# A change to a kernel

A Trainium2 kernel in raw Bass. Each change is traced through the code before it is run; then its result is given, and at the end why.

## The inputs

From the reference program:

~~~python
kernel_name = 'mk_xattn_ffn_d2_seqx_r4_0d2c97'
~~~

The reference program's inputs, by name, type and shape:

~~~text
x: float32 [4, 512, 256]
ctx_768: float32 [4, 1601, 192]
mask_BxS_bf1: bool [4, 512]
mask_BxS2_bf1: bool [4, 1601]
L0_xattn_Wq: float32 [256, 256]
L0_xattn_bq: float32 [256]
L0_xattn_Wk: float32 [192, 256]
L0_xattn_bk: float32 [256]
L0_xattn_Wv: float32 [192, 256]
L0_xattn_bv: float32 [256]
L0_xattn_Wo: float32 [256, 256]
L0_xattn_bo: float32 [256]
L0_ffn_Wg: float32 [256, 8]
L0_ffn_W11: float32 [8, 256, 512]
L0_ffn_W12: float32 [8, 256, 512]
L0_ffn_W2: float32 [8, 512, 256]
L1_xattn_Wq: float32 [256, 128]
L1_xattn_Wk: float32 [192, 128]
L1_xattn_Wv: float32 [192, 256]
L1_xattn_W_film_in: float32 [256, 512]
L1_xattn_b_film_in: float32 [512]
L1_xattn_W_film_out: float32 [256, 512]
L1_xattn_b_film_out: float32 [512]
L1_xattn_g_norm_in: float32 [256]
L1_xattn_b_norm_in: float32 [256]
L1_xattn_g_norm_out: float32 [256]
L1_xattn_b_norm_out: float32 [256]
L1_xattn_g_ffn: float32 [256]
L1_xattn_b_ffn: float32 [256]
L1_xattn_W1: float32 [256, 1024]
L1_xattn_b1: float32 [1024]
L1_xattn_W2: float32 [1024, 256]
L1_xattn_b2: float32 [256]
L1_xattn_log_dt: float32 [256]
L1_xattn_A_re: float32 [256, 64]
L1_xattn_A_im: float32 [256, 64]
L1_xattn_C_re: float32 [256, 64]
L1_xattn_C_im: float32 [256, 64]
L1_xattn_D_skip: float32 [256]
L1_xattn_mod_gate: float32 []
L1_ffn_Wq: float32 [16, 64, 256]
L1_ffn_Wk: float32 [16, 64, 256]
L1_ffn_Wv: float32 [8, 64, 256]
L1_ffn_Ws: float32 [16, 8, 256]
L1_ffn_Wd: float32 [16, 8, 256]
L1_ffn_Wo: float32 [8, 256, 64]
~~~

## The kernel

This version passes the check below. Parts that the changes do not touch are left out, as marked.

~~~python
from contextlib import ExitStack
import numpy as np
import concourse.bass as bass
from concourse import mybir
F32 = mybir.dt.float32
BF16 = mybir.dt.bfloat16
U8 = mybir.dt.uint8
I32 = mybir.dt.int32
ALU = mybir.AluOpType
ACT = mybir.ActivationFunctionType
AX = mybir.AxisListType
P = 128
NBATCH, SEQ, DIM = 4, 512, 256
QUARTER = 32
TILES = SEQ // P
DCH = DIM // P
GKEYS, DCTX = 1601, 192
# ... lines 18 to 20 left out
COLS = [(c, min(512, GKEYS - c)) for c in range(0, GKEYS, 512)]
# ... lines 22 to 28 left out
NEXP, INNER = 8, 512
ICH = INNER // P
H1, D1, TOPK = 4, 32, 32
# ... lines 32 to 48 left out
def program(nc, a, dbg=None):
    ctx = ExitStack()
    with ctx:
# ... lines 52 to 59 left out
        xt = sb("xt", [P, TILES, DIM])
        xn = sb("xn", [P, TILES, DIM])
        xnT = sb("xnT", [P, DCH, SEQ])
# ... lines 63 to 70 left out
        wg = sb("wg", [P, DCH, NEXP])
        wq1 = sb("wq1", [P, DCH, H1 * D1])
# ... lines 73 to 76 left out
        norm_g = sb("norm_g", [P, 3, DIM])
        norm_b = sb("norm_b", [P, 3, DIM])
# ... lines 79 to 85 left out
        ident = sb("ident", [P, P])
# ... lines 87 to 119 left out
        ps = ctx.enter_context(nc.psum_tensor("ps", [P, 8, 512], F32))
# ... lines 121 to 158 left out
        gl = at(o, [TILES, NEXP]); o += 32
# ... lines 160 to 173 left out
        q1z = at(o, [H1, SEQ]); o += H1 * SEQ
# ... lines 175 to 279 left out
        xn_ready = sem("xn_ready")
        xT_done = sem("xT_done")
        xT_ready = sem("xT_ready")
# ... lines 283 to 309 left out
        x1_ready = sem("x1_ready")
        gl_done = sem("gl_done")
# ... lines 312 to 316 left out
        fused_ready = sem("fused_ready")
        down_done = sem("down_done")
        down_read = sem("down_read")
        c_done = sem("c_done")
        c_ready = sem("c_ready")
        q1_clear = sem("q1_clear")
        q1_done = sem("q1_done")
        q1_ready = sem("q1_ready")
# ... lines 325 to 390 left out
        def _(sp):
# ... lines 392 to 416 left out
            const(wg[:, :, :], a["wg"].rearrange("(c p) n -> p c n", p=P))
            const(wq1[:, :, :], a["wq1"].rearrange("(c p) n -> p c n", p=P))
# ... lines 419 to 423 left out
            for i in range(3):
                bcast(norm_g[:, i, :], a["norm_g"][i])
                bcast(norm_b[:, i, :], a["norm_b"][i])
# ... lines 427 to 435 left out
            with sp.Fori(0, NBATCH) as b:
                sp.wait_ge(in_xn, TILES * b + TILES + 1)
                sp.dma_start(x[:, :, :], a["x"][b + 1].rearrange("(t p) d -> p t d", p=P)).then_inc(in_x, 16)
                sp.wait_ge(in_k_done, DCH * len(COLS) * (b + 1) + 1)
# ... lines 440 to 452 left out
            with sp.Fori(0, NBATCH) as b:
# ... lines 454 to 456 left out
                for g in range(4):
                    hs = slice(4 * g, 4 * g + 4)
                    rows = slice(4 * g * D0, (4 * g + 4) * D0)
                    for i, part in enumerate(SPLIT_K):
                        sp.dma_start(k_stack[i * D0:(i + 1) * D0, hs, :],
                                     k_spill[b, part, rows].rearrange("(h d) k -> d h k", d=D0)).then_inc(stacked[g], 16)
                    for i, part in enumerate(SPLIT_Q):
                        sp.dma_start(q_stack[i * D0:(i + 1) * D0, hs, :],
                                     q_spill[b, part, rows].rearrange("(h d) k -> d h k", d=D0)).then_inc(stacked[g], 16)
                for e in range(NEXP):
# ... lines 467 to 475 left out
                sp.wait_ge(down_done, TILES * NEXP)
# ... lines 477 to 503 left out
        def mix_values(eng, g, tmp, link):
            hs = slice(4 * g * D2, (4 * g + 4) * D2)
# ... lines 506 to 508 left out
            for e in range(E2):
# ... lines 510 to 512 left out
                if e:
                    link(eng.tensor_tensor(v2[:, :, hs], v2[:, :, hs], tmp, ALU.add))
# ... lines 515 to 517 left out
        def _(pool):
# ... lines 519 to 538 left out
            with pool.Fori(0, NBATCH) as b:
                vpad = v0.rearrange("p k (h w) -> p k h w", w=V0W)
                G.memset(v0[P // 2:P, KCH - 1, :], 0.0).then_inc(v0_pads, 1)
                pool.wait_ge(v0_pads, 1)
                G.memset(vpad[:, 0:KCH - 1, :, D0 + 1:V0W], 0.0).then_inc(v0_pads, 1)
                G.memset(vpad[:, 0:KCH - 1, :, D0:D0 + 1], 1.0).then_inc(v0_pads, 1)
                pool.wait_ge(v0_pads, 3)
# ... lines 546 to 553 stand in the diff
                    if h:
                        mean = p_mean[:, t % 2, 0:GKEYS]
                        pool.wait_ge(p1_scaled, n + 1)
                        if n > 1:
                            pool.wait_ge(p1_added, n - 1 - t)
                        G.tensor_tensor(mean, mean, probs1[:, n % 3, 0:GKEYS], ALU.add).then_inc(p1_added, 1)
# ... lines 560 to 574 left out
                def link(ins):
                    steps[0] += 1
                    ins.then_inc(p_step, 1)
                    pool.wait_ge(p_step, steps[0])
# ... lines 579 to 582 left out
        def attn_turned(act, A, t):
            if t >= 1:
                act.wait_ge(ctx_half, DCH * t)
            for j in range(4):
                act.wait_ge(aT_done, 4 * t + j + 1)
                k0, k1 = 4 * j, min(4 * j + 4, KCH)
                if k1 == KCH and KW[-1] < P:
                    A(attnT[0:KW[-1], KCH - 1, :], ps[0:KW[-1], 4 + j, (KCH - 1 - k0) * P:(KCH - k0) * P],
                      ACT.Copy).then_inc(aT_ready, 1)
                    k1 -= 1
                if k1 > k0:
                    A(attnT[:, k0:k1, :], ps[:, 4 + j, 0:(k1 - k0) * P].rearrange("p (k q) -> p k q", q=P),
                      ACT.Copy).then_inc(aT_ready, 1)
        @block.scalar
        def _(act):
# ... lines 598 to 604 left out
            A(s_t[9], s_t[9], ACT.Sin, scale=RAD, bias=quarter[:, 0:1]).then_inc(setup_a, 1)
            A(s_t[10], s_t[10], ACT.Sin, scale=RAD).then_inc(setup_a, 1)
            act.wait_ge(setup_v, 4)
            A(s_y, s_y, ACT.Sin, scale=RAD, bias=phase[:, 1:2]).then_inc(setup_a, 1)
            A(s_x, s_x, ACT.Sin, scale=RAD, bias=phase[:, 0:1]).then_inc(setup_a, 1)
            act.wait_ge(setup_v, 5)
            kw = k_w.rearrange("p a b -> p (a b)")
            A(kw, kw, ACT.Sin, scale=RAD, bias=phase[:, 0:1]).then_inc(setup_a, 1)
# ... lines 613 to 623 left out
            with act.Fori(0, NBATCH) as b:
                for c in range(DCH):
                    act.wait_ge(in_xT_done, DCH * b + c + 1 + 1)
                    A(xnT[:, c, :], ps[:, 4 + c, :], ACT.Copy).then_inc(in_xT_ready, 1)
# ... lines 628 to 632 left out
                for g in range(DCH):
                    A(q_f[:, g, :], ps[:, 6 + g, :], ACT.Identity, bias=bq0[:, g:g + 1], scale=D0 ** -0.5)
                    ins = A(q_p[:, 0, g, :], ps[:, 6 + g, :], ACT.Identity, bias=bq0[:, g:g + 1], scale=D0 ** -0.5)
                ins.then_inc(in_q_read, 1)
                n = 0
                for g in range(DCH):
                    for c0, w in COLS:
                        act.wait_ge(in_k_done, DCH * len(COLS) * b + n + 2)
# ... lines 641 to 645 left out
                    A(k_p[:, 1, g, 0:GKEYS], k_r[:, g, :], ACT.Copy).then_inc(in_k_mid, 1)
# ... lines 647 to 656 left out
            def attend_general():
# ... lines 658 to 660 left out
                for h in range(H0):
                    for k in range(KCH):
# ... lines 663 to 665 left out
                        if h >= 1 and k == 2:
# ... lines 667 to 669 left out
                            A(o_part[:, (h - 1) % 2, :], ps[:, 4 + (h - 1) % 2, :], ACT.Copy).then_inc(o0_ready, 1)
                act.wait_ge(pv0_done, H0 * KCH)
                act.wait_ge(o0_turned, H0 - 2)
                A(o_part[:, (H0 - 1) % 2, :], ps[:, 4 + (H0 - 1) % 2, :], ACT.Copy).then_inc(o0_ready, 1)
            with act.Fori(0, NBATCH) as b:
                n_ln = [0]
                n_xT = [0]
                def deviation_of(t):
                    n_ln[0] += 1
                    act.wait_ge(ln_var, n_ln[0])
                    A(ln_std[:, t:t + 1], ln_mv[:, t, 1:2], ACT.Sqrt, bias=eps[:, 0:1]).then_inc(ln_dev, 1)
                def deviation():
                    n_ln[0] += TILES
                    act.wait_ge(ln_var, n_ln[0])
                    A(ln_std[:, :], ln_mv[:, :, 1], ACT.Sqrt, bias=eps[:, 0:1]).then_inc(ln_dev, 1)
                def turned():
                    for c in range(DCH):
                        n_xT[0] += 1
                        act.wait_ge(xT_done, n_xT[0])
                        A(xnT[:, c, :], ps[:, 4 + c, :], ACT.Copy).then_inc(xT_ready, 1)
                with act.If(use_general != 0):
                    attend_general()
                with act.Else():
                    attend_bounded()
                turned()
# ... lines 695 to 706 stand in the diff
                    act.wait_ge(gv_done, n + 1)
# ... lines 708 to 720 stand in the diff
                        act.wait_ge(w1_ready, n - 3)
                    if n == 3:
                        act.wait_ge(c_done, len(COLS) + KCH)
                    A(s_sb[n % 4][:, 0:GKEYS], wide(0, GKEYS), ACT.Copy).then_inc(s1_ready, 1)
                def context_out(t):
                    act.wait_ge(ctx_half, DCH * (t + 1))
                    A(c_tT[:, :, t * P:(t + 1) * P], ps[:, 4, 0:DCH * P].rearrange("p (c q) -> p c q", q=P), ACT.Copy).then_inc(ctx_ready, 1)
# ... lines 728 to 732 left out
                def scale_head(n):
                    t = n // H1
                    act.wait_ge(p1_kept, n + 1)
                    act.wait_ge(w1_ready, n + 1)
                    if n % H1 == 0 and t >= 2:
                        act.wait_ge(aT_done, 4 * (t - 1))
                    p = probs1[:, n % 3, 0:GKEYS]
# ... lines 740 to 745 stand in the diff
                    act.wait_ge(top_ready, n + 1)
                    if n >= 3:
                        probs_used(n - 3)
                    bias = stat1[:, n % 3, NEG:NEG + 1]
                    A(probs1[:, n % 3, 0:GKEYS], s_sb[n % 4][:, 0:GKEYS], ACT.Exp, bias=bias).then_inc(e1_ready, 1)
                    act.wait_ge(count_done, n + 1)
                    A(kept_by_col[0:1, :], ps[0:1, 7, 3 * P:4 * P], ACT.Copy, accum_out=kept[0:1, n:n + 1]).then_inc(count_ready, 1)
# ... lines 753 to 756 left out
                    if n % H1 == 2 and n > H1:
                        attn_turned(act, A, n // H1 - 1)
                    if n % H1 == 0 and n > H1:
                        context_out(n // H1 - 2)
# ... lines 761 to 767 stand in the diff
                for i in range(HCH):
                    act.wait_ge(h_done, i + 1)
                    A(hid[:, i, :], ps[:, i % 4, :], ACT.Gelu, bias=b1[:, i:i + 1]).then_inc(h_ready, 1)
                for t in range(TILES):
                    deviation_of(t)
                    deviation_of(t)
                turned()
                for t in range(TILES):
                    act.wait_ge(pv_done, t + 1)
                    A(proj_v[:, t, :], ps[:, t, :], ACT.Copy).then_inc(pv_ready, 1)
# ... lines 778 to 780 left out
                for i in range(H2 // 2):
                    act.wait_ge(qk2_done, 2 * i + 1)
                    for j in range(2):
                        r = slice(j * D2, (j + 1) * D2)
                        ins = A(q2z[r, 2 * i + j, :], ps[r, (2 * i) % 4, :], ACT.Copy, scale=D2 ** -0.5)
                    ins.then_inc(qk2_ready, 1)
                    act.wait_ge(qk2_done, 2 * i + 2)
                    A(kT2[:, i, :], ps[:, (2 * i + 1) % 4, :], ACT.Copy).then_inc(qk2_ready, 1)
                for n in range(NG + 2):
                    if n >= 2:
# ... lines 791 to 794 left out
                        A(pT2[:, m % 2, :], ps[:, 2 + m % 2, :], ACT.Copy).then_inc(p2T_ready, 1)
# ... lines 796 to 802 left out
                for t in range(TILES):
# ... lines 804 to 806 left out
                    A(zT[:, t % 2, :], ps[:, t % 2, :], ACT.Copy).then_inc(zT_ready, 1)
                end_of_batch(act, b)
        @block.tensor
        def _(pe):
            mm, tr = nc.tensor.matmul, nc.tensor.transpose
            pe.wait_ge(setup_v, 7)
            for g in range(DIM // 4):
                ins = mm(ps[:, g // 8, (g % 8) * 4 * LA:(g % 8 + 1) * 4 * LA], k_w[:, 4 * g:4 * g + 4, :].rearrange("p d b -> p (d b)"),
# ... lines 815 to 817 left out
            for j in range(FCH):
                for c in range(SEQ // P):
                    ins = mm(ps[:, 2 + j // 2, (j % 2) * DIM:(j % 2 + 1) * DIM], dft_s[:, c, j * P:(j + 1) * P], k_time[:, c, :],
# ... lines 821 to 826 left out
            def in_turn(n):
                pe.wait_ge(in_xn, TILES * n + 1)
                for c in range(DCH):
                    for t in range(TILES):
                        ins = tr(ps[:, 4 + c, t * P:(t + 1) * P], xn[:, t, c * P:(c + 1) * P], ident[:, :])
                    ins.then_inc(in_xT_done, 1)
            in_turn(1)
            with pe.Fori(0, NBATCH) as b:
                pe.wait_ge(in_xT_ready, DCH * b + DCH)
                for g in range(DCH):
                    for c in range(DCH):
                        ins = mm(ps[:, 6 + g, :], wq0[:, c, g * P:(g + 1) * P], xnT[:, c, :], start=(c == 0), stop=(c == DCH - 1))
# ... lines 839 to 841 left out
                for g in range(DCH):
                    if g:
                        pe.wait_ge(in_k_read, DCH * b + g)
                    for c0, w in COLS:
                        for c in range(CTXCH):
                            ins = mm(ps[:, n % 4, 0:w], wk0[:, c, g * P:(g + 1) * P], ctxT[:, c, c0:c0 + w],
# ... lines 848 to 852 left out
                for g in range(DCH):
                    for j in range(P // QUARTER):
                        ins = mm(ps[QUARTER * j:QUARTER * (j + 1), 6, :], head_sum_w[:, g, :], q_sq[:, g, :], start=(g == 0), stop=(g == DCH - 1))
                ins.then_inc(in_norms_done, 1)
                pe.wait_ge(in_squares, 2 * b + 2 + 1)
                for g in range(DCH):
                    for j, (c0, w) in enumerate(COLS):
                        ins = mm(ps[QUARTER * j:QUARTER * (j + 1), 7, 0:w], head_sum_w[:, g, :], k_sq[:, g, c0:c0 + w],
# ... lines 861 to 866 left out
            mm(ps[0:1, 7, 0:1], bounded[:, :], ones[:, :], start=True, stop=True).then_inc(bounds_done, 1)
            pe.wait_ge(path_known, 1)
            use_general = pe.value_load(general[0:1, 0:1], min_val=0, max_val=1)
            def attend_bounded():
                NCK = H0 * KCH
                def pair(m):
                    if m >= 2:
                        pe.wait_ge(pair_probs, m - 1)
                    for i in range(2):
# ... lines 876 to 879 left out
                        ins = mm(ps[:, 2 * (m % 2) + i, :], k_stack[0:NSPLIT, h, k * P:(k + 1) * P], q_stack[0:NSPLIT, h, :],
                                 start=True, stop=True)
                    ins.then_inc(pair_scores, 1)
                def group(g):
                    pe.wait_ge(pair_probs, 2 * g + 2)
                    for n in range(4 * g, 4 * g + 4):
# ... lines 886 to 889 left out
                        ins = mm(ps[32 * j:32 * j + 32, 4 + h % 2, :], v0[:, k, h * V0W:(h + 1) * V0W], probs0[:, n % 8, :],
                                 start=(k < 4), stop=(k >= KCH - 4))
                    ins.then_inc(group_values, 1)
                def turn(h):
                    pe.wait_ge(head_out, h + 1)
                    if h >= 2:
                        pe.wait_ge(attn0_ready, h - 1)
                    for t in range(TILES):
                        ins = mm(ps[:, 6 + h % 2, t * V0W:(t + 1) * V0W], o_part[:, h % 2, t * P:(t + 1) * P],
                                 fold[:, :], start=True, stop=True)
                    ins.then_inc(head_turned, 1)
                pair(0)
                pair(1)
                turned = 0
                for g in range(NCK // 4):
# ... lines 905 to 908 left out
                    if 4 * (g - 1) >= KCH * (turned + 1):
                        turn(turned)
                        turned += 1
                for h in range(turned, H0):
                    turn(h)
            def attend_general():
                for g in range(4):
                    pe.wait_ge(stacked[g], 32 * NSPLIT // D0)
                for n in range(H0 * TILES):
# ... lines 918 to 920 left out
                    for j, (c0, w) in enumerate(COLS):
                        ins = mm(ps[:, 4 * (n % 2) + j, 0:w], q_stack[0:NSPLIT, h, t * P:(t + 1) * P],
# ... lines 923 to 925 left out
                for t in range(TILES):
                    ins = tr(ps[0:H0, 0, t * P:(t + 1) * P], neg_max[:, t, :], ident[:, :])
# ... lines 928 to 930 left out
                def value_product(n):
# ... lines 932 to 936 left out
                    mm(ps[32 * j:32 * j + 32, 4 + h % 2, :], v0[0:KW[k], k, h * V0W:(h + 1) * V0W], probs0[0:KW[k], n % 4, :],
                       start=(k < 4), stop=(k >= KCH - 4)).then_inc(pv0_done, 1)
                def turn_head(h):
# ... lines 940 to 942 left out
                    for t in range(TILES):
                        ins = mm(ps[:, 7, (h % 4) * P + t * V0W:(h % 4) * P + (t + 1) * V0W], o_part[:, h % 2, t * P:(t + 1) * P],
# ... lines 945 to 948 left out
                for n in range(NCK + LAG):
                    if n < NCK:
                        h, k = n // KCH, n % KCH
                        if k == 0:
                            if h >= 1:
                                pe.wait_ge(low_ready, h)
                            mm(ps[:, 6, :], max_rows[:, :], q_stack[:, h, :], start=True, stop=True).then_inc(low_done, 1)
                        if n >= 4:
                            pe.wait_ge(t0_clipped, n - 3)
                        mm(ps[0:KW[k], n % 4, :], k_stack[:, h, k * P:k * P + KW[k]], q_stack[:, h, :],
# ... lines 959 to 964 left out
            with pe.Fori(0, NBATCH) as b:
                n_xT = [0]
                n_src = [0]
                def turn(src, ready=None):
                    for t in range(TILES):
                        if ready is not None:
                            pe.wait_ge(xn_ready, ready * TILES + t + 1)
                        for c in range(DCH):
                            ins = tr(ps[:, 4 + c, t * P:(t + 1) * P], src[:, t, c * P:(c + 1) * P], ident[:, :])
                            if t == TILES - 1:
                                ins.then_inc(xT_done, 1)
                    n_xT[0] += DCH
                pe.wait_ge(ctx_loaded, 16 * b + 16)
                for k in range(KCH):
                    if k >= 4:
                        pe.wait_ge(v0_ready, k - 3)
                    for c in range(CTXCH):
                        ins = mm(ps[0:KW[k], k % 4, 0:DIM], ctxT[:, c, k * P:k * P + KW[k]], wv0[:, c, :],
# ... lines 983 to 990 left out
                turn(attn0)
                pe.wait_ge(xT_ready, n_xT[0])
                for t in range(TILES):
                    for c in range(DCH):
                        ins = mm(ps[:, t, 0:DIM], xnT[:, c, t * P:(t + 1) * P], wo0[:, c, :], start=(c == 0), stop=(c == DCH - 1))
                    ins.then_inc(y0_done, 1)
                for n in range(len(COLS) + KCH):
                    if n >= 2:
                        pe.wait_ge(c_ready, n - 1)
                    for c in range(CTXCH):
                        if n < len(COLS):
                            c0, w = COLS[n]
                            ins = mm(ps[:, 6 + n % 2, 0:w], wk1[:, c, :], ctxT[:, c, c0:c0 + w], start=(c == 0), stop=(c == CTXCH - 1))
                        else:
                            k = n - len(COLS)
# ... lines 1006 to 1021 stand in the diff
                            pe.wait_ge(down_read, m - 3)
                        for i in range(ICH):
                            ins = mm(ps[:, 4 + m % 4, 0:DIM], fused[:, e % 2, i * SEQ + t * P:i * SEQ + (t + 1) * P], w2e[e % 2][:, i, :],
                                     start=(i == 0), stop=(i == ICH - 1))
                        ins.then_inc(down_done, 1)
                for e in range(NEXP):
                    pe.wait_ge(w_loaded[e % 2], 48 * (e // 2 + 1))
                    for i in range(ICH):
                        n = e * ICH + i
                        if n >= 2:
                            pe.wait_ge(fused_ready, n - 1)
                        for j, w in enumerate((w11, w12)):
                            for c in range(DCH):
                                ins = mm(ps[:, 2 * (n % 2) + j, :], w[e % 2][:, c, i * P:(i + 1) * P], xnT[:, c, :],
                                         start=(c == 0), stop=(c == DCH - 1))
# ... lines 1037 to 1055 stand in the diff
                    ins.then_inc(s1_done, 1)
                def count(n):
                    pe.wait_ge(choice_ready, n + 1)
                    if n >= 1:
                        pe.wait_ge(count_ready, n)
                    for i in range(KCH):
                        k = -i % KCH
                        ins = mm(ps[0:1, 7, 3 * P:3 * P + KW[k]], ones_col[:, :], kept01[:, n % 2, k * P:k * P + KW[k]],
                                 start=(i == 0), stop=(i == KCH - 1))
                    ins.then_inc(count_done, 1)
                def turn_probs(t, chunks):
# ... lines 1067 to 1070 left out
                    for k in chunks:
                        ins = tr(ps[0:KW[k], 4 + k // 4, (k % 4) * P:(k % 4 + 1) * P], p_mean[:, t % 2, k * P:k * P + KW[k]], ident[:, :])
                        if k % 4 == 3 or k == KCH - 1:
                            ins.then_inc(aT_done, 1)
                def context(t, c):
                    pe.wait_ge(aT_ready, 4 * t + 4)
                    for k in range(KCH):
                        ins = mm(ps[:, 4, c * P:(c + 1) * P], v1[0:KW[k], k, c * P:(c + 1) * P], attnT[0:KW[k], k, :],
                                 start=(k == 0), stop=(k == KCH - 1))
                    ins.then_inc(ctx_half, 1)
# ... lines 1081 to 1086 stand in the diff
                    if n % H1 == 2 and n > H1:
                        turn_probs(n // H1 - 1, range(KCH - 1))
                    if n % H1 == 3 and n > H1:
                        context(n // H1 - 1, 0)
# ... lines 1091 to 1104 left out
                def film(i):
                    for t in range(TILES):
# ... lines 1107 to 1109 left out
                        for c in range(DCH):
                            ins = mm(ps[:, n % 4, :], c_tT[:, c, t * P:(t + 1) * P], film_w[:, i, c, :], start=(c == 0), stop=(c == DCH - 1))
# ... lines 1112 to 1115 left out
                for j in range(FCH // 2):
                    for half in range(2):
                        for c in range(SEQ // P):
                            ins = mm(ps[:, 4 + j, half * DIM:(half + 1) * DIM], dft[:, c, (half * (FCH // 2) + j) * P:(half * (FCH // 2) + j + 1) * P],
# ... lines 1120 to 1125 left out
                for t in range(TILES):
                    for j in range(FCH):
                        ins = mm(ps[:, t, 0:DIM], idft[:, j, t * P:(t + 1) * P], spec[:, j, :], start=(j == 0), stop=(j == FCH - 1))
                    ins.then_inc(y1_done, 1)
                turn(xn, 2)
                pe.wait_ge(xT_ready, n_xT[0])
                pe.wait_ge(ff_loaded, 32)
                for i in range(HCH):
                    if i >= 4:
                        pe.wait_ge(h_ready, i - 3)
                    for c in range(DCH):
                        ins = mm(ps[:, i % 4, :], wf1[:, c, i * P:(i + 1) * P], xnT[:, c, :], start=(c == 0), stop=(c == DCH - 1))
                    ins.then_inc(h_done, 1)
                pe.wait_ge(h_ready, HCH)
                for t in range(TILES):
                    for i in range(HCH):
                        ins = mm(ps[:, t, 0:DIM], hid[:, i, t * P:(t + 1) * P], wf2[:, i, :], start=(i == 0), stop=(i == HCH - 1))
                    ins.then_inc(f_done, 1)
                turn(xn, 3)
                pe.wait_ge(xT_ready, n_xT[0])
                pe.wait_ge(w2_loaded, 16 * 5)
                for t in range(TILES):
                    for j in range(2):
                        for c in range(DCH):
                            ins = mm(ps[:, 6 + j, t * P:(t + 1) * P], xnT[:, c, t * P:(t + 1) * P], wsd[:, c, j * P:(j + 1) * P],
                                     start=(c == 0), stop=(c == DCH - 1))
                ins.then_inc(g2_done, 1)
                for t in range(TILES):
                    for c in range(DCH):
                        ins = mm(ps[:, t, :], xnT[:, c, t * P:(t + 1) * P], wv2[:, c, :], start=(c == 0), stop=(c == DCH - 1))
                    ins.then_inc(pv_done, 1)
                pe.wait_ge(pv_ready, TILES)
                for i in range(H2):
# ... lines 1159 to 1161 left out
                    for c in range(DCH):
                        ins = mm(ps[:, i % 4, :], w[:, c, (i // 2) * P:(i // 2 + 1) * P], xnT[:, c, :], start=(c == 0), stop=(c == DCH - 1))
# ... lines 1164 to 1166 left out
                def turn_p2(n):
# ... lines 1168 to 1170 left out
                    for j in range(TILES):
                        ins = tr(ps[:, 2 + n % 2, j * P:(j + 1) * P], p2[:, n % 4, j * P:(j + 1) * P], ident[:, :])
                    ins.then_inc(p2T_done, 1)
                def value2(n):
# ... lines 1175 to 1182 left out
                    for j in range(TILES):
                        ins = mm(ps[:, 4 + h % 2, t * D2:(t + 1) * D2], pT2[:, n % 2, j * P:(j + 1) * P],
                                 v2[:, j, h * D2:(h + 1) * D2], start=(j == 0), stop=(j == TILES - 1))
                    ins.then_inc(o2_done, 1)
                for n in range(NG + 3):
                    if n < NG:
# ... lines 1189 to 1191 left out
                        mm(ps[:, S2_BANKS[n % 4], :], q2z[:, h, t * P:(t + 1) * P], kT2[:, h // 2, :], start=True, stop=True).then_inc(s2_done, 1)
# ... lines 1193 to 1196 left out
                for t in range(TILES + 1):
                    if t < TILES:
# ... lines 1199 to 1201 left out
                        for c in range(TILES):
                            ins = tr(ps[:, t % 2, c * P:(c + 1) * P], z[:, t, c * P:(c + 1) * P], ident[:, :])
                        ins.then_inc(zT_done, 1)
                    if t >= 1:
# ... lines 1206 to 1209 left out
                        for c in range(TILES):
                            ins = mm(ps[:, 6 + m % 2, 0:DIM], zT[:, m % 2, c * P:(c + 1) * P], wo2[:, c, :], start=(c == 0), stop=(c == TILES - 1))
# ... lines 1212 to 1214 left out
        def _(dve):
# ... lines 1216 to 1222 left out
                def link(ins):
                    own[0] += 1
                    ins.then_inc(chain, 1)
                    dve.wait_ge(chain, own[0])
# ... lines 1227 to 1327 left out
            def in_tokens(n):
# ... lines 1329 to 1338 left out
                for t in range(TILES):
                    V.tensor_scalar(xn[:, t, :], x[:, t, :], ln_mv[:, t, 0:1], ln_rstd[:, t:t + 1], ALU.subtract, ALU.mult).then_inc(in_xn, 1)
            def prepare(b):
                steps = [0]
                def link(ins):
                    steps[0] += 1
                    ins.then_inc(in_step, 1)
                    dve.wait_ge(in_step, IN_STEPS * b + steps[0])
# ... lines 1347 to 1364 left out
                V.tensor_reduce(norms[full:P, 1:2], ps[full:P, 7, 0:COLS[-1][1]], AX.X, ALU.max).then_inc(in_norms_read, 1)
# ... lines 1366 to 1385 left out
            def head_rows(h, out, turned, link):
                dve.wait_ge(turned, h + 1)
# ... lines 1388 to 1393 left out
                def link(ins):
                    steps[0] += 1
                    ins.then_inc(head_step, 1)
                    dve.wait_ge(head_step, steps[0])
# ... lines 1398 to 1405 left out
            def attend_general():
                steps = [0]
                def link(ins):
                    steps[0] += 1
                    ins.then_inc(general_step, 1)
                    dve.wait_ge(general_step, steps[0])
# ... lines 1412 to 1428 left out
                for h in range(H0):
                    dve.wait_ge(low_done, h + 1)
                    V.tensor_scalar(low[:, h % 2, :], ps[:, 6, :], -CLAMP, None, ALU.add).then_inc(low_ready, 1)
# ... lines 1432 to 1443 left out
            with dve.Fori(0, NBATCH) as b:
                steps = [0]
                n_ln = [0, 0]
                def link(ins):
                    steps[0] += 1
                    ins.then_inc(v_step, 1)
                    dve.wait_ge(v_step, steps[0])
                def layernorm(dst, src, event):
                    n_ln[1] += 1
                    for t in range(TILES):
                        link(V.bn_stats(ln_stats[:, t, :], src[:, t, :]))
                    for t in range(TILES):
                        V.bn_aggr(ln_mv[:, t, :], ln_stats[:, t, :]).then_inc(ln_var, 1)
                    dve.wait_ge(ln_dev, n_ln[1])
                    link(V.reciprocal(ln_rstd[:, :], ln_std[:, :]))
                    for t in range(TILES):
                        ins = V.tensor_scalar(dst[:, t, :], src[:, t, :], ln_mv[:, t, 0:1], ln_rstd[:, t:t + 1], ALU.subtract, ALU.mult)
                        if event:
                            ins.then_inc(xn_ready, 1)
                        else:
                            link(ins)
                def normalise(dst, src, t):
                    link(V.bn_stats(ln_stats[:, t, :], src[:, t, :]))
                    V.bn_aggr(ln_mv[:, t, :], ln_stats[:, t, :]).then_inc(ln_var, 1)
                    n_ln[1] += 1
                    dve.wait_ge(ln_dev, n_ln[1])
                    link(V.reciprocal(ln_rstd[:, t:t + 1], ln_std[:, t:t + 1]))
                    return V.tensor_scalar(dst[:, t, :], src[:, t, :], ln_mv[:, t, 0:1], ln_rstd[:, t:t + 1], ALU.subtract, ALU.mult)
                def rows(v):
                    return v.unsqueeze(1).to_broadcast([P, TILES, DIM])
                def top2(vals, m, oh1, oh2, tmp):
                    n = vals.shape[1]
                    first = prio[:, :].unsqueeze(1).to_broadcast([P, n, NEXP])
                    for k, oh in enumerate((oh1, oh2)):
                        src = vals if k == 0 else tmp
                        link(V.tensor_reduce(m, src, AX.X, ALU.max))
                        link(V.tensor_tensor(oh, src, per(m, NEXP), ALU.is_equal))
                        link(V.tensor_tensor(oh, oh, first, ALU.mult))
                        link(V.tensor_reduce(m, oh, AX.X, ALU.max))
                        link(V.tensor_tensor(oh, oh, per(m, NEXP), ALU.is_equal))
                        if k == 0:
                            link(V.scalar_tensor_tensor(tmp, oh, DROPPED, vals, ALU.mult, ALU.add))
                dve.wait_ge(v0_pads, 5)
                for k in range(KCH):
                    dve.wait_ge(v0_done, k + 1)
                    w = KW[k]
                    V.tensor_tensor(v0[0:w, k, :].rearrange("p (h w) -> p h w", w=V0W)[:, :, 0:D0],
                                    ps[0:w, k % 4, 0:DIM].rearrange("p (h d) -> p h d", d=D0),
                                    bv0[0:w, :].rearrange("p (h d) -> p h d", d=D0), ALU.add).then_inc(v0_ready, 1)
# ... lines 1493 to 1499 left out
                for t in range(TILES):
                    dve.wait_ge(y0_done, t + 1)
                    link(V.tensor_tensor(x[:, t, :], x[:, t, :], ps[:, t, 0:DIM], ALU.add))
                    V.tensor_tensor(x[:, t, :], x[:, t, :], bo0[:, :], ALU.add).then_inc(x1_ready, 1)
# ... lines 1504 to 1510 stand in the diff
                dve.wait_ge(g_exp, 1)
                link(V.tensor_reduce(g_red[2], g_tmp[5], AX.X, ALU.add))
                link(V.reciprocal(g_red[2], g_red[2]))
                link(V.tensor_tensor(g_tmp[5], g_tmp[5], per(g_red[2], NEXP), ALU.mult))
                link(V.tensor_tensor(g_tmp[0], g_tmp[0], g_tmp[1], ALU.add))
                link(V.tensor_tensor(g_w, g_tmp[0], g_tmp[5], ALU.mult))
                link(V.tensor_reduce(g_red[3], g_w, AX.X, ALU.add))
# ... lines 1518 to 1525 stand in the diff
                            dve.wait_ge(down_read, m - TILES + 1)
                        V.scalar_tensor_tensor(x[:, t, :], ps[:, 4 + m % 4, 0:DIM], g_w[:, t, e:e + 1], x[:, t, :],
                                               ALU.mult, ALU.add).then_inc(down_read, 1)
                for e in range(NEXP):
                    for i in range(ICH):
                        n = e * ICH + i
                        dve.wait_ge(silu_ready, n + 1)
                        if e >= 2 and i == 0:
                            dve.wait_ge(down_done, TILES * (e - 1))
                        V.tensor_tensor(fused[:, e % 2, i * SEQ:(i + 1) * SEQ], silu[:, n % 2, :], ps[:, 2 * (n % 2) + 1, :],
# ... lines 1536 to 1544 stand in the diff
                    dve.wait_ge(count_ready, n + 1)
                    V.tensor_scalar(flag[0:1, 0:1], kept[0:1, n:n + 1], float(P * TOPK), None, ALU.is_gt).then_inc(flag_ready, 1)
                    dve.wait_ge(flag_ready, n + 1)
                    undecided = dve.value_load(flag[0:1, 0:1], min_val=0, max_val=1)
                    with dve.If(undecided != 0):
# ... lines 1550 to 1610 left out
                dve.wait_ge(w1_ready, NH)
                dve.wait_ge(e1_ready, NH)
                link(V.scalar_tensor_tensor(s_cut[:, 0:GKEYS], kept01[:, n % 2, 0:GKEYS], stat1[:, n % 3, WEIGHT:WEIGHT + 1],
                                            probs1[:, n % 3, 0:GKEYS], ALU.mult, ALU.mult))
# ... lines 1615 to 1623 stand in the diff
                    dve.wait_ge(film_done, t + 1)
                    V.tensor_tensor(f_in[:, t, :], ps[:, t, :], film_b[:, 0, :], ALU.add).then_inc(film_read, 1)
                    dve.wait_ge(film_read, t + 1)
                    link(V.scalar_tensor_tensor(u[:, t, :], f_in[:, t, 0:DIM], 1.0, xn[:, t, :], ALU.add, ALU.mult))
                    V.tensor_tensor(u[:, t, :], u[:, t, :], f_in[:, t, DIM:], ALU.add).then_inc(u_ready, 1)
                dve.wait_ge(u_ready, TILES)
                link(V.tensor_tensor(dtmp[:, :, :], u[:, :, :], rows(d_skip[:, :]), ALU.mult))
                half = FCH // 2
                for j in range(half):
# ... lines 1633 to 1642 left out
                    V.tensor_tensor(spec[:, half + j, :], p4[:, 2, :], p4[:, 3, :], ALU.add).then_inc(spec_ready, 1)
                for t in range(TILES):
                    n = TILES + t
                    dve.wait_ge(film_done, n + 1)
                    V.tensor_tensor(f_out[:, t, :], ps[:, n % 4, :], film_b[:, 1, :], ALU.add).then_inc(film_read, 1)
                dve.wait_ge(film_read, 2 * TILES)
                link(V.tensor_tensor(xt[:, :, :], xt[:, :, :], f_out[:, :, DIM:], ALU.add))
                for t in range(TILES):
                    dve.wait_ge(y1_done, t + 1)
                    link(V.tensor_tensor(dtmp[:, t, :], dtmp[:, t, :], ps[:, t, 0:DIM], ALU.add))
                    link(V.scalar_tensor_tensor(dtmp[:, t, :], f_out[:, t, 0:DIM], 1.0, dtmp[:, t, :], ALU.add, ALU.mult))
                    link(V.tensor_tensor(xt[:, t, :], xt[:, t, :], dtmp[:, t, :], ALU.add))
                    link(normalise(xn, xt, t))
                    link(V.tensor_tensor(xn[:, t, :], xn[:, t, :], norm_g[:, 1, :], ALU.mult))
                    V.tensor_tensor(xn[:, t, :], xn[:, t, :], norm_b[:, 1, :], ALU.add).then_inc(xn_ready, 1)
                V.tensor_tensor(x[:, :, :], x[:, :, :], rows(norm_b[:, 2, :]), ALU.add)
                link(V.tensor_tensor(xt[:, :, :], xt[:, :, :], rows(b2[:, :]), ALU.add))
                dve.wait_ge(xn_ready, 3 * TILES)
                dve.wait_ge(h_done, 1)
                for t in range(TILES):
                    dve.wait_ge(f_done, t + 1)
                    link(V.tensor_tensor(xt[:, t, :], xt[:, t, :], ps[:, t, 0:DIM], ALU.add))
                    link(normalise(xn, xt, t))
                    link(V.tensor_tensor(xn[:, t, :], xn[:, t, :], norm_g[:, 2, :], ALU.mult))
                    link(V.tensor_tensor(x[:, t, :], x[:, t, :], xn[:, t, :], ALU.add))
                    normalise(xn, x, t).then_inc(xn_ready, 1)
# ... lines 1669 to 1673 left out
                link(V.tensor_tensor(t_oh1, t_oh1, t_oh2, ALU.add))
# ... lines 1675 to 1681 left out
                link(V.tensor_tensor(t_oh1, t_oh1, t_oh2, ALU.add))
# ... lines 1683 to 1695 left out
                def head_add(h):
                    dve.wait_ge(gated, h + 1)
                    if 0 < h < H2 - 1:
                        V.tensor_tensor(z, z, z_tmp, ALU.add).then_inc(z_added, 1)
                    if h == H2 - 1:
                        dve.wait_ge(z_added, H2 - 2)
                        for t in range(TILES):
                            V.tensor_tensor(z[:, t, :], z[:, t, :], z_tmp[:, t, :], ALU.add).then_inc(z_ready, 1)
# ... lines 1704 to 1715 left out
                for t in range(TILES):
                    dve.wait_ge(r_done, t + 1)
                    V.tensor_tensor(x[:, t, :], x[:, t, :], ps[:, 6 + t % 2, 0:DIM], ALU.add).then_inc(out_ready, 1)
                end_of_batch(dve, b)
def layout(inp):
    f = np.float32
    g = {k: np.asarray(v) for k, v in inp.items()}
    n = 2 * SEQ
    m = np.arange(SEQ)[:, None].astype(np.float64) * np.arange(SEQ)[None, :]
    cos, sin = np.cos(2 * np.pi * m / n), np.sin(2 * np.pi * m / n)
    sin[:, 0] = np.cos(np.pi * np.arange(SEQ))
    w = np.where(np.arange(SEQ) == 0, 1.0, 2.0)[:, None] / n
    head_sum_w = np.zeros((DIM, QUARTER), f)
    head_sum_w[np.arange(DIM), np.arange(DIM) // D0] = 1.0
    def rows(w):
        return np.concatenate([w, np.zeros((CTXCH * P - DCTX,) + w.shape[1:], f)])
    fold = np.zeros((P, V0W), f)
    fold[np.arange(P), np.arange(P) % V0W] = 1.0
    max_rows = np.zeros((P, P), np.uint16)
    max_rows[NSPLIT:NSPLIT + 3, :] = 0x3F80
    phase = np.zeros((P, 4), f)
    phase[:NSTATE, 0] = phase[NSTATE:, 1] = np.pi / 2
    phase[:NSTATE, 2] = phase[NSTATE:, 3] = 0.25
    ramp = np.concatenate([np.arange(LB), LB * np.arange(LA)]).astype(f)
    def columns(v):
        return np.ascontiguousarray(v.reshape(-1, P).T)
    return {
        "x": np.concatenate([g["x"], np.zeros((1, SEQ, DIM), f)]),
        "ctxT": np.stack([rows(c.T) for c in g["ctx_768"]] + [np.zeros((CTXCH * P, GKEYS), f)]),
        "tmask": np.ascontiguousarray(g["mask_BxS_bf1"].view(np.uint8).reshape(NBATCH, TILES, P).transpose(0, 2, 1)),
        "vmask": np.ascontiguousarray(g["mask_BxS2_bf1"]).view(np.uint8),
        "wq0": g["L0_xattn_Wq"], "wk0": rows(g["L0_xattn_Wk"]), "wv0": rows(g["L0_xattn_Wv"]), "wo0": g["L0_xattn_Wo"],
        "bq0": columns(g["L0_xattn_bq"]), "bk0": columns(g["L0_xattn_bk"]), "bv0": g["L0_xattn_bv"], "bo0": g["L0_xattn_bo"],
        "wg": g["L0_ffn_Wg"], "w11": g["L0_ffn_W11"], "w12": g["L0_ffn_W12"], "w2e": g["L0_ffn_W2"],
        "wq1": g["L1_xattn_Wq"], "wk1": rows(g["L1_xattn_Wk"]), "wv1": rows(g["L1_xattn_Wv"]),
        "film_w": np.stack([g["L1_xattn_W_film_in"], g["L1_xattn_W_film_out"]]),
        "film_b": np.stack([g["L1_xattn_b_film_in"], g["L1_xattn_b_film_out"]]),
        "norm_g": np.stack([g["L1_xattn_g_norm_in"], g["L1_xattn_g_ffn"], g["L1_xattn_g_norm_out"]]),
        "norm_b": np.stack([g["L1_xattn_b_norm_in"], g["L1_xattn_b_ffn"], g["L1_xattn_b_norm_out"]]),
# ... lines 1755 to 1778 left out
~~~

## The check

Each version is built for the chip and then run in the instruction-level simulator with its race detector on. The run must end, and the outputs must be finite and agree with the reference within bounds. A version can fail by a data race, a semaphore race, a deadlock, NaN or inf, wrong values, a read of memory that it has not written, or a refusal by the build. The simulator fills memory that was never written with NaN and refuses most reads of bytes that still belong to an earlier tile. The race detector takes semaphore waits and drains, with what follows from them, as order. Queue order serves between TensorE's matmuls and transposes, except in the row-tile case below; on another engine it does not order a compute instruction's write after an earlier compute instruction's read, whatever the distance. It also counts as data races, when nothing orders them, two engines on one PSUM bank and 32-partition quadrant, reads included; two matmuls from different row tiles of one tiling mode into one bank and quadrant; and two Pool instructions in which different Q7 cores both read or both write the same 16 partitions, the cores being counted from each operand's start partition. A wait on an engine's compute instruction covers its earlier compute instructions. Most reads of SBUF or PSUM bytes last written under another tensor's name are refused, padding included.

## Change 1, to the kernel above

~~~diff
--- before.py
+++ after.py
@@ -546,8 +546,7 @@
                 G.memset(vpad[0:KW[-1], KCH - 1, :, D0 + 1:V0W], 0.0).then_inc(v0_pads, 1)
                 G.memset(vpad[0:KW[-1], KCH - 1, :, D0:D0 + 1], 1.0).then_inc(v0_pads, 1)
                 pool.wait_ge(v0_pads, 5)
-                pool.wait_ge(down_read, TILES * NEXP)
-                pool.wait_ge(fused_ready, ICH * NEXP)
+                pool.wait_ge(x1_ready, TILES)
                 G.memset(q1z[:, :, :], 0.0).then_inc(q1_clear, 1)
                 def add_head(n):
                     t, h = n // H1, n % H1
@@ -695,12 +694,13 @@
                 for n, (c0, w) in enumerate(COLS):
                     act.wait_ge(c_done, n + 1)
                     A(kT1[:, c0:c0 + w], ps[:, 6 + n % 2, 0:w], ACT.Copy).then_inc(c_ready, 1)
+                    if n == 1:
+                        deviation()
+                turned()
                 for k in range(KCH):
                     n = len(COLS) + k
                     act.wait_ge(c_done, n + 1)
                     A(v1[0:KW[k], k, :], ps[0:KW[k], 6 + n % 2, 0:DIM], ACT.Copy).then_inc(c_ready, 1)
-                deviation()
-                turned()
                 act.wait_ge(gl_ready, 1)
                 A(g_tmp[5], g_tmp[4], ACT.Exp).then_inc(g_exp, 1)
                 for n in range(NEXP * ICH):
@@ -708,13 +708,25 @@
                     if n >= 2:
                         act.wait_ge(fused_ready, n - 1)
                     A(silu[:, n % 2, :], ps[:, 2 * (n % 2), :], ACT.Silu).then_inc(silu_ready, 1)
+                def turned1(bank, tokens):
+                    n_xT[0] += 1
+                    act.wait_ge(xT_done, n_xT[0])
+                    A(xnT[:, :, tokens], bank, ACT.Copy).then_inc(xT_ready, 1)
+                def queries1(n, bank, tokens):
+                    act.wait_ge(q1_done, n + 1)
+                    for h in range(H1):
+                        r = slice(h * D1, (h + 1) * D1)
+                        A(q1z[r, h, tokens], ps[r, bank, tokens], ACT.Copy,
+                          scale=float(np.float32(1) / np.sqrt(np.float32(D1)))).then_inc(q1_ready, 1)
+                first, rest = slice(0, P), slice(P, SEQ)
+                deviation_of(0)
+                turned1(ps[:, 0, 0:DCH * P].rearrange("p (c q) -> p c q", q=P), first)
+                deviation_of(1)
+                act.wait_ge(q1_clear, 1)
+                queries1(0, 1, first)
+                deviation_of(2)
+                deviation_of(3)
                 deviation()
-                turned()
-                act.wait_ge(q1_clear, 1)
-                act.wait_ge(q1_done, 1)
-                for h in range(H1):
-                    r = slice(h * D1, (h + 1) * D1)
-                    A(q1z[r, h, :], ps[r, 6, :], ACT.Copy, scale=float(np.float32(1) / np.sqrt(np.float32(D1)))).then_inc(q1_ready, 1)
                 def score_out(n):
                     act.wait_ge(s1_done, n + 1)
                     if n >= 4:
@@ -740,6 +752,8 @@
                     A(p if n % H1 else p_mean[:, t % 2, 0:GKEYS], p, ACT.Copy, scale=stat1[:, n % 3, WEIGHT:WEIGHT + 1]).then_inc(p1_scaled, 1)
                 score_out(0)
                 score_out(1)
+                turned1(ps[:, 4:4 + DCH, rest], rest)
+                queries1(1, 6, rest)
                 for n in range(TILES * H1):
                     if n + 2 < TILES * H1:
                         score_out(n + 2)
@@ -761,7 +775,6 @@
                 context_out(TILES - 2)
                 attn_turned(act, A, TILES - 1)
                 context_out(TILES - 1)
-                deviation()
                 for t in range(TILES):
                     deviation_of(t)
                 turned()
@@ -1006,16 +1019,18 @@
                             ins = mm(ps[0:KW[k], 6 + n % 2, 0:DIM], ctxT[:, c, k * P:k * P + KW[k]], wv1[:, c, :],
                                      start=(c == 0), stop=(c == CTXCH - 1))
                     ins.then_inc(c_done, 1)
-                turn(xn, 0)
-                pe.wait_ge(xT_ready, n_xT[0])
-                for t in range(TILES):
-                    for c in range(DCH):
-                        ins = mm(ps[:, 7, t * NEXP:(t + 1) * NEXP], xnT[:, c, t * P:(t + 1) * P], wg[:, c, :],
-                                 start=(c == 0), stop=(c == DCH - 1))
-                ins.then_inc(gl_done, 1)
+                    if n == len(COLS) - 2:
+                        turn(xn, 0)
+                    if n == len(COLS) + 1:
+                        pe.wait_ge(xT_ready, n_xT[0])
+                        for t in range(TILES):
+                            for c in range(DCH):
+                                ins = mm(ps[:, 4, t * NEXP:(t + 1) * NEXP], xnT[:, c, t * P:(t + 1) * P], wg[:, c, :],
+                                         start=(c == 0), stop=(c == DCH - 1))
+                        ins.then_inc(gl_done, 1)
                 pe.wait_ge(x1_ready, TILES)
-                def expert_down(e):
-                    for t in range(TILES):
+                def expert_down(e, tiles=range(TILES)):
+                    for t in tiles:
                         pe.wait_ge(fused_ready, ICH * (e + 1))
                         m = e * TILES + t
                         if m >= 4:
@@ -1037,19 +1052,32 @@
                         ins.then_inc(gv_done, 1)
                         if i == 1 and e >= 1:
                             expert_down(e - 1)
-                expert_down(NEXP - 1)
-                pe.wait_ge(down_read, NEXP * TILES)
-                turn(xt, 1)
-                pe.wait_ge(xT_ready, n_xT[0])
-                for c in range(DCH):
-                    ins = mm(ps[:, 6, :], wq1[:, c, :], xnT[:, c, :], start=(c == 0), stop=(c == DCH - 1))
-                ins.then_inc(q1_done, 1)
+                def turn1(t, banks, col, last):
+                    pe.wait_ge(xn_ready, TILES + t + 1)
+                    for c in range(DCH):
+                        ins = tr(ps[:, banks[c], col[c]:col[c] + P], xt[:, t, c * P:(c + 1) * P], ident[:, :])
+                    if last:
+                        ins.then_inc(xT_done, 1)
+                        n_xT[0] += 1
+                def queries1(bank, r):
+                    pe.wait_ge(xT_ready, n_xT[0])
+                    for c in range(DCH):
+                        ins = mm(ps[:, bank, r], wq1[:, c, :], xnT[:, c, r], start=(c == 0), stop=(c == DCH - 1))
+                    ins.then_inc(q1_done, 1)
+                first, rest = slice(0, P), slice(P, SEQ)
+                expert_down(NEXP - 1, [0, 1])
+                turn1(0, [0] * DCH, [c * P for c in range(DCH)], True)
+                expert_down(NEXP - 1, [2])
+                queries1(1, first)
+                expert_down(NEXP - 1, [3])
                 pe.wait_ge(c_ready, len(COLS) + KCH)
                 pe.wait_ge(q1_ready, H1)
                 def scores(n):
                     if n >= 1:
                         pe.wait_ge(s1_ready, n)
                     t, h = n // H1, n % H1
+                    if t == 1 and h == 0:
+                        pe.wait_ge(q1_ready, 2 * H1)
                     for j, (c0, w) in enumerate(COLS):
                         mm(ps[:, j, 0:w], q1z[:, h, t * P:(t + 1) * P], kT1[:, c0:c0 + w], start=True, stop=False)
                         ins = mm(ps[:, j, 0:w], ones_row[:, :], mask_row[0:1, c0:c0 + w], start=False, stop=True)
@@ -1081,6 +1109,10 @@
                 pe.wait_ge(mask_ready, 1)
                 scores(0)
                 scores(1)
+                pe.wait_ge(down_read, NEXP * TILES)
+                for t in range(1, TILES):
+                    turn1(t, [4 + c for c in range(DCH)], [t * P] * DCH, t == TILES - 1)
+                queries1(6, rest)
                 for n in range(TILES * H1):
                     if n + 2 < TILES * H1:
                         scores(n + 2)
@@ -1504,7 +1536,7 @@
                 dve.wait_ge(x1_ready, TILES)
                 layernorm(xn, x, True)
                 dve.wait_ge(gl_done, 1)
-                link(V.tensor_copy(gl, ps[:, 7, 0:TILES * NEXP].rearrange("p (t e) -> p t e", e=NEXP)))
+                link(V.tensor_copy(gl, ps[:, 4, 0:TILES * NEXP].rearrange("p (t e) -> p t e", e=NEXP)))
                 link(V.tensor_reduce(g_red[0], gl, AX.X, ALU.max))
                 V.tensor_tensor(g_tmp[4], gl, per(g_red[0], NEXP), ALU.subtract).then_inc(gl_ready, 1)
                 top2(gl, g_red[1], g_tmp[0], g_tmp[1], g_tmp[2])
@@ -1518,8 +1550,8 @@
                 link(V.tensor_scalar(g_red[3], g_red[3], 1e-8, None, ALU.add))
                 link(V.reciprocal(g_red[3], g_red[3]))
                 link(V.tensor_tensor(g_w, g_w, per(g_red[3], NEXP), ALU.mult))
-                def expert_sum(e):
-                    for t in range(TILES):
+                def expert_sum(e, tiles=range(TILES)):
+                    for t in tiles:
                         m = e * TILES + t
                         dve.wait_ge(down_done, m + 1)
                         if e:
@@ -1536,9 +1568,14 @@
                                         ALU.mult).then_inc(fused_ready, 1)
                         if e >= 1 and i == 3:
                             expert_sum(e - 1)
-                expert_sum(NEXP - 1)
-                dve.wait_ge(down_read, TILES * NEXP)
-                layernorm(xt, x, True)
+                for t in range(TILES):
+                    expert_sum(NEXP - 1, [t])
+                    dve.wait_ge(down_read, TILES * (NEXP - 1) + t + 1)
+                    normalise(xt, x, t).then_inc(xn_ready, 1)
+                dve.wait_ge(xn_ready, 2 * TILES)
+                layernorm(xn, xt, False)
+                link(V.tensor_tensor(xn[:, :, :], xn[:, :, :], rows(norm_g[:, 0, :]), ALU.mult))
+                link(V.tensor_tensor(xn[:, :, :], xn[:, :, :], rows(norm_b[:, 0, :]), ALU.add))
                 def settle(n):
                     s, cut = s_sb[n % 4][:, 0:GKEYS], s_cut[:, 0:GKEYS]
                     st = stat1[:, n % 3]
@@ -1615,9 +1652,6 @@
                 dve.wait_ge(p1_added, n - TILES)
                 V.tensor_tensor(mean, mean, s_cut[:, 0:GKEYS], ALU.add).then_inc(p1_added, 1)
                 dve.wait_ge(p1_added, TILES * (H1 - 1))
-                layernorm(xn, xt, False)
-                link(V.tensor_tensor(xn[:, :, :], xn[:, :, :], rows(norm_g[:, 0, :]), ALU.mult))
-                link(V.tensor_tensor(xn[:, :, :], xn[:, :, :], rows(norm_b[:, 0, :]), ALU.add))
                 dve.wait_ge(ctx_half, DCH * TILES)
                 dve.wait_ge(aT_ready, 4 * TILES)
                 for t in range(TILES):
~~~

### Trace

1. Hunks in order.
 - Pool: the `q1z` memset waits `x1_ready` >= 4 instead of `down_read`/`fused_ready` >= 32.
 - ACT: `deviation()` moves after the `kT1` copy n=1, and `turned()` before the `v1` copies. `turned1`/`queries1` are new, on banks 0, 1, then 4-5, 6. A late `deviation()` is dropped.
 - PE: `turn(xn, 0)` moves after c-matmul n=2. The gate logits move after n=5, from bank 7 to bank 4. `expert_down` is split for the last expert. `turn1`/`queries1` are added, and `scores(4)` gets a `q1_ready` wait.
 - DVE: `gl` is read from bank 4. The last expert sum is interleaved with `normalise(xt, x, t)`. `layernorm(xn, xt)` with gain and bias moves before the heads.

2. Early turn of `xn`. `COLS` has widths 512, 512, 512, 65, so `len(COLS)` is 4. PE issues n=0, 1, 2 (n=2 needs `c_ready` 1), then the turn waits `xn_ready` 1..4. That needs `ln_dev` 1, which ACT gives after its n=1 copy (`c_done` 2, already given). DVE's four `ln_var` follow `x1_ready` 4, whose `y0_done` comes from earlier PE work. ACT n=2 needs `c_done` 3, given before the turn; n=3 needs 4, given after it. ACT's `turned()` waits `xT_done` 3, 4. PE n=5 needs `c_ready` 4, given before ACT's `turned()`, and then PE waits `xT_ready` 4. No cycle.

3. Does ACT overwrite `xnT` under the y0 matmuls? Those precede the transposes in the PE queue, whose matmuls complete in program order (the Trainium skill, TensorE: Matmul & The Clock Gate). `xT_done` covers them.

4. Bank 4 for logits. ACT has copied banks 4 and 5 out by `xT_ready` 4, before the logits. DVE reads after `gl_done`. The first expert write to bank 4 is m=0, after `fused_ready` 4, which DVE gives after the linked `gl` copy. The four logit groups run one after another on disjoint columns, with `start` on c=0, so a later clear of bits hits only finished groups. Banks 6 and 7, held by the `v1` copies, are first rewritten at m=2 and 3, after `fused_ready` 4; that follows `silu_ready`, which follows those copies on ACT. Closed.

5. Layernorm counts. After the first layernorm, `ln_var` is 4 and `ln_dev` is 1. Tiles 0..3 give `ln_var` 5..8 and DVE waits `ln_dev` 2..5; ACT's `deviation_of(0..3)` waits 5..8 and gives 2..5. The next layernorm gives `ln_var` 12; ACT's `deviation()` waits 12 and gives 6. The later `deviation_of` starts at 13 against DVE's wait for 7. Both sides agree with the late `deviation()` gone.

6. Write after read on DVE. `normalise` ends with a `tensor_scalar` reading `ln_mv` and `ln_rstd` unlinked, and `layernorm(xn, xt, False)` rewrites both. `dve.wait_ge(xn_ready, 2 * TILES)` stands between; `xn_ready` is 4 + 4 = 8, exact. Tile by tile the columns are distinct. `x[:, t, :]` is written with `down_read` 28+t+1, i.e. 29..32, and waited before `bn_stats`. `xn` is rewritten while PE might read it: `gl_done` came after those transposes and DVE waited for it. The gain and bias operations are linked, and only then do the heads run. Nothing printed between there and the `u` computation writes `xn`.

7. Last expert on PE. m=28, 29 use banks 4, 5. `turn1(0)` waits `xn_ready` 5, which needs `down_done` 29, already given, and ACT's first `deviation_of`, issued after silu 31. It writes bank 0 columns 0..255. Bank 0's last user is n=30, whose silu read is covered by `fused_ready` 32, waited in `expert_down`. `xT_done` becomes 5; ACT waits 5 and copies `[P, 2, 128]` into `xnT[:, :, 0:128]`. PE issues m=30 into bank 6, waits `xT_ready` 5 and writes bank 1 columns 0..127; the DVE read of bank 1 at n=30 is finished. Then m=31 goes into bank 7, needing `down_read` 28.

8. ACT's matching order. `deviation_of(1)` needs `ln_var` 6, hence `down_done` 30. `queries1(0)` needs `q1_done` 1 and `q1_clear`. `deviation_of(2)` and `(3)` need `down_done` 31 and 32, which PE gives without waiting on them: `down_read` 28 suffices for m=31. Could `scores(0)` overwrite bank 0 or 1 while ACT reads it? It waits `q1_ready` 4, given after both copies. Closed. ACT's last `deviation()` needs only DVE and precedes `score_out(0)`; DVE reaches it without scores.

9. Second part. `scores(1)` needs `s1_ready` 1, given by `score_out(0)`. PE then waits `down_read` 32, so banks 4 to 7 are free of DVE. Tiles 1..3 wait `xn_ready` 6..8 and fill columns 128..511 of banks 4 and 5. Only tile 3 increments `xT_done`, to 6. ACT, after `score_out(1)`, waits 6 and reads `ps[:, 4:6, 128:512]`, which matches `xnT[:, :, 128:512]` in shape. A multi-bank read is allowed on trn2 (the Trainium skill, Advanced Engine Details and Errata). PE waits `xT_ready` 6 and writes bank 6 columns 128..511; `q1_done` is 2, and ACT copies to `q1z`, `q1_ready` 8.

10. `q1z` consumers. `scores(0..3)` use tile 0 only. `scores(4)`, issued at n=2, waits `q1_ready` 8. ACT issued its part before the loop, so there is no deadlock. `turn_probs` first touches banks 4-7 at n=6, after that wait. `count(0)` uses bank 7 while ACT may read bank 6: different banks. Final `n_xT` is 6 on both engines (2+2+1+1), equal to the old three turns, so later `turned()` calls agree with `turn(xn, 2)`.

11. Pool memset. Can `q1z` overlap live scratch such as `silu`, `fused` or the gate arrays, once it is cleared at `x1_ready`? `gl` and `q1z` are placed by an advancing `o`, but lines 160 to 173 and the other layouts are left out. On the printed lines, attention 0's results are consumed by `x1_ready` 4, and ACT's writes wait `q1_clear`. The old waits could have protected an overlap, or merely been late; this stays open.

12. `xt` rewritten tile by tile: its in-batch readers come later, and PE's transposes wait `xn_ready`. The score buffers are still first written after ACT's `deviation()`, which implies `down_read` 32, so their relation to the experts' memory is kept.

13. Weighing: the printed counts, banks and cross-engine orders close. The riskiest printed access is the transposes and query product in banks 0 and 1 beside live experts, closed by `fused_ready` 32 and `pe.wait_ge(q1_ready, H1)`. The residual risk is a data race through the unseen placement of `q1z`. A pass is forecast.

Verdict before the run: it passes the check (chance of passing: 77 in 100).

### Result

The version passed the check.

## Why change 1 passed

A near version deadlocked:

~~~text
DeadlockException: Deadlock detected!
simulate(): machine quiescent with 7 timeline(s) still parked — deadlock:
  Core 0: ACT waits for PL, PL waits for DVE, DVE waits for ACT.
  The program has branches, so an instruction said to be still to come may never run.
  Core 0: ACT is stuck at I-1705 (EventSemaphore, just before kernel.py:720): q1_clear (Sem187) is 0 and must be >= 1. PL I-473 (Memset, kernel.py:551) would add 1, but comes 1 instruction after I-472, where PL is stuck.
[cut]
~~~

From that version to this one:

~~~diff
--- before.py
+++ after.py
@@ -547,6 +547,5 @@
                 G.memset(vpad[0:KW[-1], KCH - 1, :, D0:D0 + 1], 1.0).then_inc(v0_pads, 1)
                 pool.wait_ge(v0_pads, 5)
-                pool.wait_ge(down_read, TILES * NEXP)
-                pool.wait_ge(fused_ready, ICH * NEXP)
+                pool.wait_ge(x1_ready, TILES)
                 G.memset(q1z[:, :, :], 0.0).then_inc(q1_clear, 1)
                 def add_head(n):
~~~

The easiest place to break is the new early `act.wait_ge(q1_clear, 1)`. ACT now executes it before `deviation_of(2)`, while DVE interleaves the last expert sums with `normalise(xt, x, t)`. At t=2 DVE has given `down_read` 31 and waits for `ln_dev` 4, which only `deviation_of(2)` gives. The 32nd `down_read` comes at t=3. The `q1z` memset must therefore not need it.

The line that keeps this right is `pool.wait_ge(x1_ready, TILES)`: `x1_ready` reaches 4 from the attention output sums, before any expert work, so Pool clears `q1z` early and ACT moves on.

The near version kept `pool.wait_ge(down_read, TILES * NEXP)`, which is 32. Its message shows the cycle: ACT waits for PL, PL for DVE, DVE for ACT, with `q1_clear` at 0 and the memset I-473 one instruction behind the stuck I-472. That I-472 is the `down_read` wait and that DVE stands at `ln_dev` 4 is likely, from the code; the message printed does not name those two semaphores.

In the earlier kernel the same Pool wait was harmless, because ACT waited for `q1_clear` only after its `deviation()`, and DVE finished all 32 sums before that layernorm. The deciding rule, that a wait cannot pass while its increment sits behind the waiter's own later work, comes from the code and the message.

On a chip. No chip run of this version is shown, and a pass in the simulator leaves that open.

The trace in hindsight. The forecast was right. Steps 5 and 8 come nearest to the cause: they pair `deviation_of` with DVE's `ln_dev` 2..5 and show that `down_done` 31 and 32 come without `deviation_of(2)` and `(3)`. Step 8 only says that `queries1(0)` "needs `q1_done` 1 and `q1_clear`" and never follows `q1_clear` to Pool. Step 11 treats the Pool change only as a possible memory overlap, though the new wait is also what breaks the cycle, so the main risk closed without being examined. Step 11 rests on the left-out placements of `q1z`. The pass settles that doubt for the checker: no race was reported on the earlier memset.

To carry over. When a consumer's wait on a buffer clear moves ahead of work that another engine needs, follow the clearing engine's own waits and check that none needs a count produced only after that work.
